# A change to a kernel

A Trainium2 kernel in raw Bass. Each change is traced through the code before it is run; then its result is given, and at the end why.

## The inputs

From the reference program:

~~~python
kernel_name = 'mk_gnn_preln_d2_gnn_r8_34df1c'
~~~

The reference program's inputs, by name, type and shape:

~~~text
x: float32 [12500, 128]
src: int32 [200000]
dst: int32 [200000]
edge_attr_128: float32 [200000, 128]
edge_weight1: float32 [200000, 1]
L0_gnn_eps: float32 [1]
L0_gnn_W1: float32 [128, 128]
L0_gnn_b1: float32 [128]
L0_gnn_W2: float32 [128, 128]
L0_gnn_b2: float32 [128]
L1_gnn_gamma: float32 [128]
L1_gnn_beta: float32 [128]
L1_gnn_Wt: float32 [256, 128]
L1_gnn_bt: float32 [128]
L1_gnn_Wq: float32 [128, 128]
L1_gnn_bq: float32 [128]
L1_gnn_Wk: float32 [128, 128]
L1_gnn_bk: float32 [128]
L1_gnn_Wv: float32 [128, 128]
L1_gnn_bv: float32 [128]
~~~

## The kernel

This version passes the check below. Parts that the changes do not touch are left out, as marked.

~~~python
from contextlib import ExitStack
import numpy as np
import concourse.bass as bass
from concourse import mybir
from concourse.alu_op_type import AluOpType as ALU
F32 = mybir.dt.float32
I32 = mybir.dt.int32
BF16 = mybir.dt.bfloat16
ACT = mybir.ActivationFunctionType
AX = mybir.AxisListType
P = 128
D = 128
N = 12500
E = 200000
WIN = 40
SUB = 2
BLOCK = P * SUB
BPC = 8
CHUNK = BPC * BLOCK
COLS = BPC * SUB
NCH = -(-E // CHUNK)
NBLK = NCH * BPC
QUADS = COLS // 4
CW = BPC * WIN
# ... lines 25 to 27 left out
TILES = -(-(N + WIN) // P)
NP = TILES * P
PARTS = 4
WIDE = 96
QSPAN = SPAN - WIN + WIDE
# ... lines 33 to 37 left out
PB = 112
KB = NBLK // PB
# ... lines 40 to 46 left out
MT = 2
MW = MT * P
STEPS = 7
assert (NCH - MID_PEEL) % 4 == 2 and 2 ** STEPS >= NCH and NCH * P == NP and NP >= MW
assert TILES % (2 * GT) == 0 and NBLK % PB == 0 and NCH % 4 == 2 and HALF <= 512
def wait(eng, sem, value):
    if isinstance(value, int) and value <= 0:
        return
    eng.wait_ge(sem, value)
# ... lines 56 to 62 left out
def engine_loop(eng, start, end):
    return eng.bass.Fori(start, end, engines=[eng.engine], hint_back_edge=True, head_slot={eng.engine: 0})
class Chunk:
    def __init__(self, base, n):
        self.j, self.k = n % 2, n % 4
        self.c = n if base is None else 4 * base + n
        self.h = n // 2 if base is None else 2 * base + n // 2
        self.g = n // 4 if base is None else base + n // 4
        self.last = base is None and n == NCH - 1
        self.at = n if base is None else None
        self.base, self.n = base, n
        self.two_before = (n - 2) % 4, (n - 2) // 4 + 1 if base is None else base + (n - 2) // 4 + 1
# ... lines 75 to 84 left out
def over_stages(eng, step, deep=4, peel=PEEL, ahead=0):
    def at(base, n):
        step(*(Chunk(base, n - k) if base is not None or 0 <= n - k < NCH else None for k in range(-ahead, deep)))
# ... lines 88 to 96 left out
def build_gnn(nc, a):
    with ExitStack() as ctx:
        def sb(name, shape, dt=F32):
            return ctx.enter_context(nc.sbuf_tensor(name, shape, dt))
# ... lines 101 to 103 left out
        qk = nc.dram_tensor("qk_cols", [D, NW], F32, kind="Internal").ap()
        ck = nc.dram_tensor("qk_bias_cols", [1, NW], F32, kind="Internal").ap()
        fades = nc.dram_tensor("fades", [2, SPAN], F32, kind="Internal").ap()
        first = nc.dram_tensor("first_starts", [1, NBLK + NCH], F32, kind="Internal").ap()
        g = {
            "acc": sb("acc", [P, NW]),
            "ident": sb("ident", [P, P]),
            "ones": sb("ones", [P, P]),
            "iota": sb("iota", [P, WIN]),
# ... lines 113 to 120 stand in the diff
            "pos": sb("pos", [1, NCH], I32),
            "idx0": sb("idx0", [P, COLS], I32),
            "rows_init": sb("rows_init", [33, 1]),
            "ln_eps": sb("ln_eps", [P, 1]),
# ... lines 125 to 130 stand in the diff
        with nc.sbuf_tensor("rows", [33, NW], F32) as rows:
            g["rows"] = rows
            attention_sweeps(nc, a, g, arow, qk, ck, fades, first, res, span)
class Stage:
    def __init__(self, nc, ctx, name):
        self.nc, self.ctx, self.name, self.sems = nc, ctx, name, []
    def sb(self, name, shape, dt=F32):
        return self.ctx.enter_context(self.nc.sbuf_tensor(f"{self.name}_{name}", shape, dt))
    def two(self, name, shape, dt=F32):
# ... lines 140 to 153 left out
        at = 0
# ... lines 155 to 161 left out
def head(nc, a, g, first, qk, ck, raw0, raw1, idx, weights):
    with ExitStack() as ctx:
        st = Stage(nc, ctx, "head")
        iota_i = st.sb("iota_i", [P, WIN], I32)
        tiles_i = st.sb("tiles_i", [1, NCH], I32)
# ... lines 167 to 171 left out
        by_block = st.sb("by_block", [PB, KB, BLOCK], I32)
        by_edge = st.sb("by_edge", [P, NBLK, SUB], I32)
        low, high = st.sb("low_p", [PB, KB]), st.sb("high_p", [PB, KB])
        low_row, high_row, wide = (st.sb(x, [1, NBLK]) for x in ("low_row", "high_row", "wide"))
        chunk_low, latest = st.sb("chunk_low", [1, NCH]), st.sb("latest", [1, NCH])
        steps_i, steps = st.sb("steps_i", [1, NCH], I32), st.sb("steps", [1, NCH])
# ... lines 178 to 192 left out
        def _(sp):
# ... lines 194 to 196 left out
            sp.dma_start(by_edge[:, :, :], a["dst_cols"].rearrange("p (b s) -> p b s", s=SUB)).then_inc(dst_in, 16)
# ... lines 198 to 210 left out
        def _(gp):
            gp.memset(g["ident"][:, :], 0.0).then_inc(zeroed, 1)
            gp.iota(iota_i[:, :], pattern=[[1, WIN]], base=0, channel_multiplier=0).then_inc(iota_ready, 1)
            gp.iota(tiles_i[:, :], pattern=[[P, NCH]], base=0, channel_multiplier=0).then_inc(iota_ready, 1)
            gp.iota(steps_i[:, :], pattern=[[MW, NCH]], base=0, channel_multiplier=0).then_inc(steps_ready, 1)
            gp.wait_ge(zeroed, 1)
            gp.affine_select(out=g["ident"][:, :], in_=g["ident"][:, :], compare_op=ALU.not_equal, fill=1.0,
                             base=0, pattern=[[-1, P]], channel_multiplier=1).then_inc(identity_ready, 1)
# ... lines 219 to 224 left out
        def _(act):
            act.wait_ge(ones_ready, 1)
            act.activation(g["acc"][:, :], g["ones"][:, 0:1].to_broadcast([P, NW]), ACT.Copy, scale=0.0).then_inc(acc_ready, 1)
            act.wait_ge(acc_ready, 1)
        @block.vector
        def _(v):
            v.memset(zero[:, :], 0.0).then_inc(zero_ready, 1)
            v.memset(g["ones"][:, :], 1.0).then_inc(ones_ready, 1)
# ... lines 233 to 240 left out
            v.tensor_scalar(g["eps1"][:, :], g["eps1"][:, :], 1.0, None, ALU.add).then_inc(float_ready, 1)
# ... lines 242 to 255 left out
            v.tensor_scalar(latest[:, :], chunk_low[:, :], float(SPAN - WIN), None, ALU.add).then_inc(latest_ready, 1)
            v.tensor_copy(start[0:1, NBLK:NBLK + NCH], chunk_low[:, :]).then_inc(start_ready, 1)
            v.wait_ge(latest_ready, 1)
            v.tensor_tensor(by_chunk(start[0:1, 0:NBLK]), by_chunk(low_row[:, :]),
                            latest[:, :].unsqueeze(2).to_broadcast([1, NCH, BPC]), ALU.min).then_inc(start_ready, 1)
            v.wait_ge(start_ready, 2)
            v.tensor_tensor(wide[:, :], high_row[:, :], start[0:1, 0:NBLK], ALU.subtract).then_inc(tables_ready, 1)
# ... lines 263 to 265 left out
            v.tensor_scalar(ahead[0:1, 0:NCH - 1], lows[0:1, 1:NCH], float(-MW), 0.0, ALU.add, ALU.max).then_inc(judged, 1)
# ... lines 267 to 281 left out
            v.tensor_tensor(g["spots"][0][:, :], lag[STEPS % 2][:, at:], steps[:, :], ALU.add).then_inc(lagged, 1)
            v.tensor_reduce(three[0:1, 0:1], falls[0:1, 0:NCH - 1], AX.X, ALU.max).then_inc(judged, 1)
            v.wait_ge(tables_ready, 3)
            v.tensor_scalar(three[0:1, 1:2], widest[:, :], float(1 - WIN), None, ALU.add).then_inc(judged, 1)
            v.wait_ge(lagged, STEPS + 2)
            v.tensor_scalar(three[0:1, 2:3], g["spots"][0][0:1, NCH - 1:NCH], -1.0, float(NP - MW),
                            ALU.mult, ALU.add).then_inc(judged, 1)
# ... lines 289 to 291 left out
            v.tensor_scalar(again[:, :], reach[:, :], 0.0, float(WIN), ALU.is_gt, ALU.mult).then_inc(judged, 1)
            v.wait_ge(judged, 12)
            v.tensor_tensor(g["span"][0:1, 0:1], widest[:, :], again[:, :], ALU.add).then_inc(judged, 1)
# ... lines 295 to 299 left out
        def _(pe):
            pe.wait_ge(identity_ready, 1)
            def turn(column, out, ready, turned):
                pe.wait_ge(ready, 1)
                for k in range(KB):
                    at = 512 * (k // 4) + PB * (k % 4)
                    mm = pe.matmul(out[0:1, at:at + PB], column[:, k:k + 1], g["ident"][0:PB, 0:PB], start=True, stop=True)
                mm.then_inc(turned, 1)
            turn(low, low_ps, low_ready, low_turned)
            turn(high, high_ps, high_ready, high_turned)
def next_windows(v, g, w, capped, bank):
    half = NBLK // 2
# ... lines 312 to 314 left out
    v.tensor_copy(g["base"][:, :], capped[:, :]).then_inc(w["tables"], 1)
    v.tensor_tensor(g["offset"][:, :].rearrange("p (c b) -> p c b", b=BPC),
                    capped[:, 0:NBLK].rearrange("p (c b) -> p c b", b=BPC),
                    capped[:, NBLK:NBLK + NCH].unsqueeze(2).to_broadcast([1, NCH, BPC]),
                    ALU.subtract).then_inc(w["tables"], 1)
    v.tensor_scalar(g["start"][:, :], g["start"][:, :], float(WIN), None, ALU.add).then_inc(w["tables"], 1)
    v.wait_ge(w["spread"], 2)
    for k in range(2):
        v.tensor_tensor(g["rel"][:, k * half:(k + 1) * half, :], g["dst"][:, k * half:(k + 1) * half, :],
                        bank[k][:, 0:half].unsqueeze(2).to_broadcast([P, half, SUB]),
# ... lines 325 to 328 left out
def spread_starts(pe, g, w, capped, bank):
    half = NBLK // 2
    pe.wait_ge(w["capped"], 1)
    for k in range(2):
        pe.matmul(bank[k][:, 0:half], g["ones"][0:1, :], capped[:, k * half:(k + 1) * half],
                  start=True, stop=True).then_inc(w["spread"], 1)
    pe.wait_ge(w["tables"], 7)
def spot(eng, reg, g, c):
    eng.load([reg], g["pos"][0:1, bass.ds(c, 1)])
    return eng.snap(reg, min_val=0, max_val=NP - MW)
def onehot_op(v, g, out, c, op=ALU.is_equal):
    rel = g["rel"][:, bass.ds(c * BPC, BPC), :].rearrange("p b s -> p (b s)")
    return v.tensor_tensor(out[:, :, :], g["iota"][:, :].unsqueeze(1).to_broadcast([P, COLS, WIN]),
                           rel.unsqueeze(2).to_broadcast([P, COLS, WIN]), op)
def load_bases(eng, regs, g, c):
    eng.load(regs, g["base"][0:1, bass.ds(c * BPC, BPC)])
def load_span(eng, reg, g, c):
    eng.load([reg], g["base"][0:1, bass.ds(NBLK + c, 1)])
def load_offsets(eng, regs, g, c):
    eng.load(regs, g["offset"][0:1, bass.ds(c * BPC, BPC)])
def window(eng, reg):
    return eng.snap(reg, min_val=0, max_val=N)
def inside(eng, reg):
    return eng.snap(reg, min_val=0, max_val=SPAN - WIN)
def moment_buffers(st, g, name, tiles=MT):
# ... lines 354 to 364 left out
def deviation(act, m, s, c, g, tiles=MT):
# ... lines 366 to 374 left out
def hold(gp, g, held, c):
    wait(gp, held, c)
    gp.tensor_tensor(g["spare"][0:1, 0:1], g["ones"][0:1, 0:1], g["ones"][0:1, 0:1], ALU.mult).then_inc(held, 1)
def gather_chunk(gp, idx, rows, out, done, op=ALU.bypass, cols=range(COLS)):
    for k in cols:
        gp.indirect_dma_start(out=out[:, k, :], out_offset=None, in_=rows[:, :], compute_op=op,
                              in_offset=bass.IndirectOffsetOnAxis(ap=idx[:, k:k + 1], axis=0)).then_inc(done, 16)
def gin_sweeps(nc, a, g, h0, first, res, arow, qk, ck):
    with ExitStack() as ctx:
        st = Stage(nc, ctx, "gin")
        W = {k: st.sb("w_" + k, [P, D]) for k in ("W1", "W2", "Wt", "Wq", "WkT", "b2", "bt")}
        col = {k: st.sb("c_" + k, [P, 1]) for k in ("b1", "bq", "bk", "gamma", "beta")}
        raw0, raw1 = st.sb("raw0", [P, COLS, D]), st.sb("raw1", [P, AHEAD, D])
        idx = [st.sb(f"idx{k}", [P, COLS], I32) for k in range(4)]
# ... lines 389 to 393 left out
        span = nc.values_load(g["span"][0:1, 0:1], min_val=0, max_val=N + WIN)
        hs = [st.sb(f"hs{k}", [P, COLS, D]) for k in range(4)]
        xg, hg = ([st.sb(f"{x}{u}", [P, GT, D]) for u in range(4)] for x in ("xg", "hg"))
        h0n, zT = st.sb("n_h0", [P, MT, D]), st.sb("n_zT", [P, MW])
        mg = [moment_buffers(st, g, f"mg{u}", GT) for u in range(2)]
        mr, m0 = moment_buffers(st, g, "mr", COLS), moment_buffers(st, g, "m0")
        hot = st.two("hot", [P, COLS, WIN])
        x, r, A = st.two("x", [P, MT, D]), st.two("r", [P, MT, D]), st.two("A", [P, MT, D])
        u, hT, q = st.sb("n_u", [P, MW]), st.sb("n_hT", [P, MW]), st.sb("n_q", [P, MW])
        y, x1, h2, hn = (st.sb("n_" + k, [P, MT, D]) for k in ("y", "x1", "h2", "hn"))
# ... lines 404 to 408 left out
        t_ps, a_ps = ta_bank[:, 0:MW], ta_bank[:, MW:2 * MW]
        q_ps, k_ps, c_ps = qk_bank[:, 0:MW], qk_bank[:, MW:2 * MW], c_bank[0:1, 0:MW]
        z_ps = c_bank[:, MW:2 * MW]
        bank = [qk_bank, c_bank]
        capped = hs[3][0:1, :, :].rearrange("p k d -> p (k d)")[:, 0:NBLK + NCH]
        w = {"capped": st.sem("w_capped"), "tables": st.sem("w_tables"), "spread": st.sem("w_spread")}
        held, lists_again = st.sem("held"), st.sem("lists_again")
        idx_in, gathered = ([st.sem(f"{k}_{n}") for n in range(4)] for k in ("idx_in", "gathered"))
        x_in, r_out, a_out, q_out = st.sem2("x_in"), st.sem2("r_out"), st.sem2("a_out"), st.sem2("q_out")
        hot_ready, sums_ready, added = st.sem("hot_ready"), st.sem("sums_ready"), st.sem("added")
# ... lines 419 to 422 left out
        names = ("h0n", "z_ps", "zT", "u_ps", "u_sb", "y_ps", "y_sb", "x1", "h2", "r", "hn", "t_ps", "hT", "a_ps", "a_sb",
# ... lines 424 to 445 left out
        rows_at = lambda rows, at: rows[bass.ds(at, MW), :].rearrange("(t p) d -> p t d", p=P)
        with nc.Fori(0, span + 1, WIN):
            with nc.Block() as block:
                @block.sync
                def _(sp):
# ... lines 451 to 453 left out
                    def first_lists():
                        for m in range(NCH - 4, NCH):
                            sp.wait_ge(gathered[m % 4], landed(Chunk(None, m)))
                        for n in range(1, 5):
                            sp.dma_start(idx[n % 4][:, :], src[n]).then_inc(lists_again, 16)
                    def step(a1, f, p0, p1, p2, r4, a5):
                        if a1 and (a1.at is None or a1.at > 4):
                            wait(sp, gathered[a1.k], landed(Chunk(a1.base, a1.n - 4)))
                            sp.dma_start(idx[a1.k][:, :], src[bass.ds(a1.c, 1)].rearrange("a p k -> p (a k)")).then_inc(idx_in[a1.k], 16)
# ... lines 463 to 469 left out
                        if f and f.at is not None and f.at < len(groups):
                            for G in groups[f.at]:
                                node_rows(G)
                        if a5:
# ... lines 474 to 480 left out
                            sp.dma_start(qk[:, bass.ds(at, MW)], kq[m.j][:, :]).then_inc(q_out[m.j], 16)
                            wait(sp, s["c_sb"], m.c + 1)
                            sp.dma_start(ck[:, bass.ds(at, MW)], cq[m.j][:, :]).then_inc(q_out[m.j], 16)
# ... lines 484 to 498 left out
                def _(gp):
                    def step(f, bk, p1, p2, r4, a5):
                        if f and f.at != 0:
# ... lines 502 to 509 left out
                            gather_chunk(gp, idx[f.k], a["x"] if f.at is not None and f.at < RAW else h0, hs[f.k], gathered[f.k],
# ... lines 511 to 513 left out
                def _(pe):
                    spread_starts(pe, g, w, capped, bank)
                    def add_rows(bk):
                        c, j = bk.c, bk.j
                        wait(pe, gathered[bk.k], landed(bk))
                        if bk.at is not None and bk.at < RAW:
                            pe.wait_ge(rows_normed, COLS * (bk.at + 1))
                        wait(pe, hot_ready, c + 1)
                        wait(pe, added, (c - 1) * BPC)
                        for b in range(BPC):
                            for k in range(b * SUB, (b + 1) * SUB):
                                mm = pe.matmul(sums[j][:, b * WIN:(b + 1) * WIN], hs[bk.k][:, k, :], hot[j][:, k, :],
                                               start=(k % SUB == 0), stop=(k % SUB == SUB - 1))
                        mm.then_inc(sums_ready, 1)
                    def first_product(m):
                        at = spot(pe, u_reg, g, m.c)
                        wait(pe, added, (m.c + 1) * BPC)
                        wait(pe, s["u_sb"], m.c)
                        pe.matmul(u_ps, W["W1"][:, :], g["acc"][:, bass.ds(at, MW)], start=True, stop=False)
                        wait(pe, s["zT"], m.c + 1)
                        pe.matmul(u_ps, W["W1"][:, :], zT[:, :], start=False, stop=True).then_inc(s["u_ps"], 1)
                    def turn_own(m):
                        wait(pe, s["h0n"], (m.c + 1) * MT)
                        wait(pe, s["zT"], m.c)
                        for t in range(MT):
                            mm = pe.transpose(z_ps[:, t * P:(t + 1) * P], h0n[:, t, :], g["ident"][:, :])
                        mm.then_inc(s["z_ps"], 1)
                    def second_product(m):
                        wait(pe, s["u_sb"], m.c + 1)
                        wait(pe, s["y_sb"], m.c)
                        for t in range(MT):
                            mm = pe.matmul(y_ps[:, t * P:(t + 1) * P], u[:, t * P:(t + 1) * P], W["W2"][:, :],
                                           start=True, stop=True)
                        mm.then_inc(s["y_ps"], 1)
                    def turn(m):
                        wait(pe, s["hn"], (m.c + 1) * MT)
                        wait(pe, s["hT"], m.c)
                        for t in range(MT):
                            mm = pe.transpose(t_ps[:, t * P:(t + 1) * P], hn[:, t, :], g["ident"][:, :])
                        mm.then_inc(s["t_ps"], 1)
                    def by_source(m):
                        wait(pe, s["hT"], m.c + 1)
                        wait(pe, s["a_sb"], m.c)
                        for t in range(MT):
                            mm = pe.matmul(a_ps[:, t * P:(t + 1) * P], hT[:, t * P:(t + 1) * P], W["Wt"][:, :],
                                           start=True, stop=True)
                        mm.then_inc(s["a_ps"], 1)
# ... lines 561 to 581 left out
                def _(act):
# ... lines 583 to 602 left out
                    def norm0(m):
                        wait(act, s0["shift"], m.c + 1)
                        wait(act, s["z_ps"], m.c)
                        for t in range(MT):
# ... lines 607 to 616 left out
                    def affine(m):
                        wait(act, s["t_ps"], m.c + 1)
                        wait(act, s["q_ps"], m.c)
                        act.activation(hT[:, :], t_ps, ACT.Identity, bias=col["beta"][:, 0:1],
# ... lines 621 to 630 left out
                    def norm1(m):
                        wait(act, s1["shift"], m.c + 1)
                        wait(act, s["r"], m.c)
                        for t in range(MT):
                            act.activation(h2[:, t, :], x1[:, t, :], ACT.Relu, bias=m1["shift"][:, t:t + 1],
                                           scale=m1["rstd"][:, t:t + 1]).then_inc(s["h2"], 1)
                    def norm2(m):
                        wait(act, s2["shift"], m.c + 1)
                        wait(act, s["t_ps"], m.c)
                        for t in range(MT):
                            act.activation(hn[:, t, :], h2[:, t, :], ACT.Identity, bias=m2["shift"][:, t:t + 1],
                                           scale=m2["rstd"][:, t:t + 1]).then_inc(s["hn"], 1)
                    def step(f, bk, p1, p2, r4, a5):
# ... lines 644 to 663 left out
                        if bk and bk.at is not None and bk.at < RAW:
                            edge_rows(bk.at)
                        if f and f.at is not None and f.at < len(groups):
# ... lines 667 to 674 left out
                def _(v):
# ... lines 676 to 683 left out
                    def edge_rows(n):
                        wait(v, gathered[n % 4], landed(Chunk(None, n)))
# ... lines 686 to 688 left out
                    def own(m):
                        wait(v, x_in[m.j], 16 * (m.h + 1))
                        moments(v, [x[m.j][:, k, :] for k in range(MT)], m0, s0, m.c, w["tables"])
                    def residual(m):
                        wait(v, s["y_ps"], m.c + 1)
                        v.tensor_tensor(y[:, :, :], y_ps.rearrange("p (t d) -> p t d", t=MT),
                                        W["b2"][:, :].unsqueeze(1).to_broadcast([P, MT, D]), ALU.add).then_inc(s["y_sb"], 1)
                        wait(v, s["r"], m.c)
                        wait(v, s["y_sb"], m.c + 1)
                        v.scalar_tensor_tensor(out=x1[:, :, :], in0=y[:, :, :], scalar=0.0, in1=x[m.j][:, :, :],
                                               op0=ALU.max, op1=ALU.add).then_inc(s["x1"], 1)
                        wait(v, s["x1"], m.c + 1)
                        moments(v, [x1[:, k, :] for k in range(MT)], m1, s1, m.c, w["tables"])
                    def sources(m):
                        wait(v, a_out[m.j], 16 * m.h)
                        wait(v, s["a_ps"], m.c + 1)
                        v.tensor_tensor(A[m.j][:, :, :], a_ps.rearrange("p (t d) -> p t d", t=MT),
                                        W["bt"][:, :].unsqueeze(1).to_broadcast([P, MT, D]), ALU.add).then_inc(s["a_sb"], 1)
                    def renorm(m):
                        wait(v, s["h2"], (m.c + 1) * MT)
                        moments(v, [h2[:, k, :] for k in range(MT)], m2, s2, m.c, w["tables"])
                        wait(v, r_out[m.j], 16 * m.h)
                        v.tensor_tensor(r[m.j][:, :, :], x1[:, :, :], h2[:, :, :], ALU.add).then_inc(s["r"], 1)
                    def add_sums(bk):
                        load_bases(v, dve_regs, g, bk.c)
                        for b in range(BPC):
                            at = window(v, dve_regs[b])
# ... lines 716 to 719 left out
                            wait(v, added, bk.c * BPC + b)
                            v.tensor_tensor(g["acc"][:, bass.ds(at, WIN)], g["acc"][:, bass.ds(at, WIN)],
                                            sums[bk.j][:, b * WIN:(b + 1) * WIN], ALU.add).then_inc(added, 1)
                    def step(f, bk, p1, p2, r4, a5):
# ... lines 724 to 730 left out
                        if p1:
                            wait(v, s["h2"], p1.c * MT)
# ... lines 733 to 737 left out
                        if bk:
                            wait(v, s["h0n"], bk.c * MT)
                            scales(v, m0, s0, bk.c)
                        if p1:
                            wait(v, s["hn"], p1.c * MT)
                            scales(v, m2, s2, p1.c)
                        if bk and bk.at is not None and bk.at < RAW:
                            edge_rows(bk.at)
                        if f and f.at is not None and f.at < len(groups):
# ... lines 747 to 755 left out
                    v.wait_ge(added, NCH * BPC)
            st.renew()
        return span
def attention_sweeps(nc, a, g, arow, qk, ck, fades, first, res, span):
    with ExitStack() as ctx:
        st = Stage(nc, ctx, "attention")
        acc, rows = g["acc"], g["rows"]
        wgt = st.two("wgt", [P, COLS])
        idx = st.two("idx", [P, COLS], I32)
        t = [st.sb(f"t{k}", [P, COLS, D]) for k in range(4)]
# ... lines 766 to 771 stand in the diff
        qw, cw = st.two("qw", [P, QSPAN]), st.two("cw", [P, SPAN])
        zeros = st.sb("zeros", [1, QSPAN], BF16)
        miss, attn = st.sb("miss", [P, COLS, WIN]), st.sb("attn", [P, COLS])
        biased = st.sb("biased", [P, COLS, WIN])
        masked = st.two("masked", [P, COLS, WIN])
        xm = st.sb("xm", [P, CW])
        bm = st.sb("bm", [2 * WIN, BPC // 2])
        mdiff, fade = st.sb("mdiff", [1, SPAN]), st.two("fade", [P, SPAN])
        e_hot = st.two("e_hot", [P, COLS, WIDE])
        pre_ps, t_ps = st.ps("pre_ps"), st.ps("t_ps")
        sc_ps = st.ps("sc_q", (P, 1024))
        xm_bank, row_bank = st.ps("xm_bank"), st.ps("row_bank")
        sum_ps, tot_ps = st.ps("sum_ps"), st.ps("tot_ps")
        bank = [xm_bank, row_bank]
        end_ps = xm_bank[:, 0:MT * (D + 1)].rearrange("p (t n) -> p t n", t=MT)
        w = {"capped": st.sem("w_capped"), "tables": st.sem("w_tables"), "spread": st.sem("w_spread")}
        held = st.sem("held")
        rr_in, o_out = st.sem2("rr_in"), st.sem2("o_out")
        idx_in, qw_in, fade_in, fade_out = (st.sem2(x) for x in ("idx_in", "qw_in", "fade_in", "fade_out"))
        gathered = [[st.sem(f"gathered_{k}_{q}") for q in range(QUADS)] for k in range(4)]
        ev_in, edge_in = st.sem2("ev_in"), g["edge_in"]
        wgt_in = st.sem2("wgt_in")
# ... lines 794 to 800 stand in the diff
            (nc.sync, "att_sp"), (nc.vector, "att_last"), (nc.vector, "att_mid")))
        rr_reg, o_reg, end_reg = (e.alloc_register(x) for e, x in (
            (nc.sync, "att_rr"), (nc.sync, "att_out"), (nc.scalar, "att_end")))
        block_regs = [nc.vector.alloc_register(f"att_block{b}") for b in range(BPC)]
        pe_regs = [[nc.tensor.alloc_register(f"att_pe{k}_{b}") for b in range(BPC)] for k in range(4)]
        half = COLS // 2
        rows_at = lambda rows, at: rows[bass.ds(at, MW), :].rearrange("(t p) d -> p t d", p=P)
        start_in, cleared, rows_ready = g["start_in"], g["cleared"], g["rows_ready"]
        capped = t[3][0:1, :, :].rearrange("p k d -> p (k d)")[:, 0:NBLK + NCH]
        nc.sync.wait_ge(g["start_out"], 16)
        nc.sync.dma_start(g["start"][:, :], first).then_inc(start_in, 16)
        nc.scalar.activation(rows[:, :], g["ones"][0:33, 0:1].to_broadcast([33, NW]), ACT.Copy,
# ... lines 813 to 819 left out
        for j in range(2):
            nc.vector.memset(e_hot[j][:, :, :], 0.0).then_inc(cleared, 1)
# ... lines 822 to 826 left out
        nc.vector.wait_ge(start_in, 16)
        with nc.Fori(0, span + 1, WIN):
            with nc.Block() as block:
                @block.sync
                def _(sp):
                    def loads(f):
                        c, h, j = f.c, f.h, f.j
                        if f.at == 0:
                            sp.wait_ge(w["tables"], 7)
# ... lines 836 to 843 stand in the diff
                            sp.dma_start(evT[half][:, :],
                                         a["edge_attr_cols"][bass.ds(c, 1), :, half * CHUNK // 2:(half + 1) * CHUNK // 2].rearrange(
# ... lines 846 to 856 stand in the diff
                        wait(sp, fade_out[j], 16 * (h + 1))
                        sp.dma_start(fade[j][:, :], fades[j:j + 1, :].to_broadcast([P, SPAN])).then_inc(fade_in[j], 16)
                    def own_rows(e):
                        at = spot(sp, rr_reg, g, e.c)
                        wait_alone(sp, w["tables"], o_out[e.j], 16 * e.h)
                        sp.dma_start(rr[e.j][:, :, :], rows_at(res, at)).then_inc(rr_in[e.j], 16)
                    def store(e):
                        at = spot(sp, o_reg, g, e.c)
                        wait_alone(sp, w["tables"], o_out[1 - e.j], 16 * (e.h + e.j))
                        wait(sp, s["end_sum"], e.c + 1)
                        sp.dma_start(rows_at(a["out"], at), rr[e.j][:, :, :]).then_inc(o_out[e.j], 16)
                    def step(f, mid, late, last, c4, c5, c6):
# ... lines 869 to 880 left out
                def _(gp):
                    def step(f, bk):
                        if f:
# ... lines 884 to 886 left out
                            wait(gp, s["t_used"], PARTS * (f.c - 3))
                            hold(gp, g, held, f.c)
                            for q in range(QUADS):
                                gather_chunk(gp, g["idx0"] if f.at == 0 else idx[f.j], arow, t[f.k], gathered[f.k][q],
                                             cols=range(4 * q, 4 * q + 4))
                    over_chunks(gp, step)
                @block.tensor
                def _(pe):
                    spread_starts(pe, g, w, capped, bank)
# ... lines 896 to 902 stand in the diff
                        if q % 2 == 0:
                            wait(pe, ev_in[q // 2], 16 * (c + 1))
                        pe.matmul(pre_ps[:, :], w_edge[:, :], evT[q // 2][:, 512 * (q % 2):512 * (q % 2 + 1)],
# ... lines 906 to 912 stand in the diff
                        mm.then_inc(s["t_ps"], 1)
                    def scores(f, q):
                        c, h, j = f.c, f.h, f.j
                        if q == 0:
                            wait(pe, qw_in[j], 32 * (h + 1))
                            wait(pe, s["biased"], BPC * c)
                        for n in range(4 * q, 4 * q + 4):
                            if n % SUB == 0:
                                off = inside(pe, pe_regs[f.k][n // SUB])
                            o = 512 * (n // half) + (n % half) * WIN
                            mm = pe.matmul(sc_ps[:, o:o + WIDE], tT[q % 2][:, (n % 4) * P:(n % 4 + 1) * P],
                                           qw[j][:, bass.ds(off, WIDE)], start=True, stop=True)
                        mm.then_inc(s["sc_q"], 1)
# ... lines 926 to 933 stand in the diff
                        mm.then_inc(s["xm_ps"], 1)
# ... lines 935 to 973 stand in the diff
                        mm.then_inc(s["end_ps"], 1)
                    def step(f, mid, late, last, e):
                        if f:
                            load_offsets(pe, pe_regs[f.k], g, f.c)
                            turn_rows(f, 0)
                        if mid:
                            turn_scores(mid)
                        if f:
# ... lines 982 to 984 left out
                        if mid:
                            spread_maxima(mid)
# ... lines 987 to 995 left out
                            turn_gelu(f, 3)
                            scores(f, 3)
                        if mid:
                            spread_running(mid)
                        if late:
                            sums(late)
                    over_stages(pe, step, 5, 2 * PEEL)
                @block.scalar
# ... lines 1004 to 1011 stand in the diff
                        act.activation(t[f.k][:, 4 * q:4 * q + 4, :].rearrange("p k d -> p (k d)"), t_ps[:, :],
                                       ACT.Copy).then_inc(s["t_sb"], 1)
                    def exps(bk):
                        c, h, j = bk.c, bk.h, bk.j
                        wait(act, s["mdiff"], c + 1)
                        wait(act, fade_out[1 - j], 16 * (h + j))
                        act.activation(fade_row[:, :], mdiff[:, :], ACT.Exp).then_inc(s["fade"], 1)
                        wait(act, s["below"], BPC * (c + 1))
                        wait(act, s["sums_ps"], c - 1)
                        act.activation(e_hot[j][:, :, 0:WIN], masked[j][:, :, :], ACT.Exp).then_inc(s["e_hot"], 1)
                        wait(act, s["fade"], c + 1)
                        wait(act, fade_in[j], 16 * h)
                        wait(act, s["sadded"], c - 1)
                        act.dma_start(fades[j:j + 1, :], fade_row[:, :]).then_inc(fade_out[j], 16)
# ... lines 1026 to 1034 stand in the diff
                        for k in range(MT):
                            act.activation(end_ps[:, k, 0:D], end_ps[:, k, 0:D], ACT.Gelu,
                                           scale=rden[:, k:k + 1]).then_inc(s["end_gelu"], 1)
                    def step(f, mid, late, last, e):
                        if f:
                            gelu(f, 0)
                            gelu(f, 1)
                            copy_t(f, 0)
                            gelu(f, 2)
                            copy_t(f, 1)
                            gelu(f, 3)
                        if e:
                            end_gelu(e)
# ... lines 1048 to 1050 left out
                        if mid:
                            exps(mid)
# ... lines 1053 to 1056 left out
                def _(v):
                    next_windows(v, g, w, capped, bank)
                    by_b = lambda x: x.rearrange("p (b s) n -> p b s n", s=SUB)
                    win3 = lambda x: x.rearrange("p (b n) -> p b n", n=WIN)
# ... lines 1061 to 1063 left out
                    def score(f):
                        c, h, j = f.c, f.h, f.j
                        load_offsets(v, block_regs, g, c)
                        for b in range(BPC):
                            off = inside(v, block_regs[b])
# ... lines 1069 to 1071 left out
                            if b % (BPC // 2) == 0:
                                wait(v, s["sc_q"], QUADS * c + (QUADS // 2 if b == 0 else QUADS))
                            cols, o = slice(b * SUB, (b + 1) * SUB), 512 * (b * SUB // half) + b * SUB % half * WIN
                            v.tensor_tensor(biased[:, cols, :], sc_ps[:, o:o + SUB * WIN].rearrange("p (s n) -> p s n", s=SUB),
                                            cw[j][:, bass.ds(off, WIN)].unsqueeze(1).to_broadcast([P, SUB, WIN]),
                                            ALU.add).then_inc(s["biased"], 1)
                        wait(v, s["miss"], c + 1)
                        wait(v, s["biased"], BPC * (c + 1))
                        v.scalar_tensor_tensor(biased[:, :, :], miss[:, :, :], 0.0, biased[:, :, :],
                                               ALU.is_equal, ALU.mult).then_inc(s["prod"], 1)
                        wait(v, s["prod"], c + 1)
                        v.tensor_reduce(attn[:, :], biased[:, :, :], AX.X, ALU.add).then_inc(s["score"], 1)
                        wait(v, s["score"], c + 1)
                        wait(v, wgt_in[j], 16 * (h + 1))
                        v.tensor_tensor(attn[:, :], attn[:, :], wgt[j][:, :],
                                        ALU.mult).then_inc(s["attn"], 1)
                        wait(v, s["attn"], c + 1)
                        wait(v, s["e_hot"], c - 1)
                        v.scalar_tensor_tensor(masked[j][:, :, :], miss[:, :, :], -FAR,
# ... lines 1091 to 1097 stand in the diff
                        c, h, j = last.c, last.h, last.j
                        load_span(v, last_reg, g, c)
                        at = window(v, last_reg)
# ... lines 1101 to 1109 stand in the diff
                        v.tensor_tensor(nodes, nodes, sum_ps[:, 0:SPAN], ALU.add).then_inc(s["added"], 1)
                        wait(v, s["sfaded"], c + 1)
                        v.tensor_tensor(total, total, tot_ps[32:33, 0:SPAN], ALU.add).then_inc(s["sadded"], 1)
# ... lines 1113 to 1119 stand in the diff
                        c = bk.c
                        load_span(v, mid_reg, g, c)
# ... lines 1122 to 1131 stand in the diff
                            wait(v, s["raised"], BPC * c + b)
                            v.tensor_tensor(some, some, row_bank[0:1, b * WIN:(b + 1) * WIN], ALU.max).then_inc(s["raised"], 1)
                        wait(v, s["raised"], BPC * (c + 1))
                        wait(v, s["fade"], c)
# ... lines 1136 to 1155 stand in the diff
                        v.reciprocal(rden[:, :], den[:, :]).then_inc(s["rden"], 1)
                    def end_sum(e):
                        wait(v, s["end_gelu"], MT * (e.c + 1))
                        wait(v, rr_in[e.j], 16 * (e.h + 1))
                        v.tensor_tensor(rr[e.j][:, :, :], end_ps[:, :, 0:D], rr[e.j][:, :, :], ALU.add).then_inc(s["end_sum"], 1)
                    def step(f, mid, late, last, e):
                        if last:
                            add_sums(last)
                        if f:
# ... lines 1165 to 1179 stand in the diff
                    v.wait_ge(s["kept"], NCH)
            st.renew()
def kernel(x, src, dst, edge_attr_128, edge_weight1, L0_gnn_eps, L0_gnn_W1, L0_gnn_b1, L0_gnn_W2, L0_gnn_b2,
           L1_gnn_gamma, L1_gnn_beta, L1_gnn_Wt, L1_gnn_bt, L1_gnn_Wq, L1_gnn_bq, L1_gnn_Wk, L1_gnn_bk,
           L1_gnn_Wv, L1_gnn_bv):
    import concourse.bacc as bacc
    from concourse.bass_utils import run_bass_kernel_spmd
    pad = NCH * CHUNK - E
    def chunked(v, fill):
        v = np.concatenate([np.asarray(v).reshape(-1), np.full(pad, fill, np.asarray(v).dtype)])
        return v.reshape(NCH, BPC, P, SUB).transpose(0, 2, 1, 3)
    dst_pad = np.concatenate([np.asarray(dst), np.full(pad, N, np.asarray(dst).dtype)])
    cols = lambda v: np.ascontiguousarray(v.transpose(1, 0, 2, 3).reshape(P, NBLK * SUB))
    edges = np.pad(np.asarray(edge_attr_128), ((0, pad), (0, 0))).reshape(NCH, BPC, P, SUB, D)
    arrays = {
# ... lines 1195 to 1197 left out
        "dst_blocks": dst_pad.reshape(NBLK, BLOCK),
# ... lines 1199 to 1214 left out
~~~

## The check

Each version is built for the chip and then run in the instruction-level simulator with its race detector on. The run must end, and the outputs must be finite and agree with the reference within bounds. A version can fail by a data race, a semaphore race, a deadlock, NaN or inf, wrong values, a read of memory that it has not written, or a refusal by the build. The simulator fills memory that was never written with NaN and refuses most reads of bytes that still belong to an earlier tile. The race detector takes semaphore waits and drains, with what follows from them, as order. Queue order serves between TensorE's matmuls and transposes, except in the row-tile case below; on another engine it does not order a compute instruction's write after an earlier compute instruction's read, whatever the distance. It also counts as data races, when nothing orders them, two engines on one PSUM bank and 32-partition quadrant, reads included; two matmuls from different row tiles of one tiling mode into one bank and quadrant; and two Pool instructions in which different Q7 cores both read or both write the same 16 partitions, the cores being counted from each operand's start partition. A wait on an engine's compute instruction covers its earlier compute instructions. Most reads of SBUF or PSUM bytes last written under another tensor's name are refused, padding included.

## Change 1, to the kernel above

~~~diff
--- before.py
+++ after.py
@@ -113,8 +113,6 @@
             "dst": sb("dst", [P, NBLK, SUB]),
             "rel": sb("rel", [P, NBLK, SUB]),
             "start": sb("start", [1, NBLK + NCH]),
-            "base": sb("base", [1, NBLK + NCH], I32),
-            "offset": sb("offset", [1, NBLK], I32),
             "span": sb("span", [1, 1], I32),
             "spots": [sb("spots_first", [1, NCH]), sb("spots_later", [1, NCH])],
             "spot": sb("spot", [1, NCH]),
@@ -125,6 +123,8 @@
             "eps1": sb("eps1", [P, 1]),
             "spare": sb("spare", [1, 1]),
         }
+        places = sb("places", [33, NBLK + NCH], I32)
+        g["base"], g["offset"] = places[0:1, :], places[32:33, 0:NBLK]
         for k in ("weights_in", "spot_ready", "raw0_in", "raw1_in", "start_out", "start_in", "cleared", "rows_ready", "edge_in"):
             g[k] = ctx.enter_context(nc.semaphore(k))
         span = gin_sweeps(nc, a, g, h0, first, res, arow, qk, ck)
@@ -766,6 +766,7 @@
         evT = [st.sb(f"evT{half}", [P, CHUNK // 2]) for half in range(2)]
         w_edge, wv, bv = st.sb("w_edge", [P, D]), st.sb("wv", [P, D + 1]), st.sb("bv", [33, D + 1])
         rr, den, rden = st.two("rr", [P, MT, D]), st.sb("den", [P, MT]), st.sb("rden", [P, MT])
+        pairs = st.sb("pairs", [P, BPC, WIN])
         tc, lines = st.sb("tc", [P, MW]), st.sb("lines", [65, SPAN])
         mnew, own_total, fade_row = lines[0:1, :], lines[32:33, 0:MW], lines[64:65, :]
         tT = st.two("tT", [P, 512])
@@ -794,7 +795,7 @@
         names = ("pre_ps", "tT_sb", "t_ps", "t_sb", "sc_q", "miss", "biased", "prod", "score", "attn", "masked", "xm", "xm_ps",
                  "bm", "bm_ps", "mold", "raised", "mnew_ps", "mdiff", "kept", "fade", "below", "e_hot",
                  "t_used", "sums_ps", "faded", "added", "sfaded", "sadded",
-                 "took", "end_ps", "den", "rden", "end_gelu", "end_sum")
+                 "pairs", "took", "end_ps", "den", "rden", "end_gelu", "end_sum")
         s = {k: st.sem("a_" + k) for k in names}
         src = a["src_chunks"]
         sp_reg, last_reg, mid_reg = (e.alloc_register(x) for e, x in (
@@ -836,8 +837,7 @@
                         load_span(sp, sp_reg, g, c)
                         k, uses = f.two_before
                         if f.at != 0:
-                            for q in range(QUADS):
-                                wait(sp, gathered[k][q], 64 * uses)
+                            wait(sp, gathered[k][QUADS - 1], 64 * uses)
                             sp.dma_start(idx[j][:, :], src[bass.ds(c, 1)].rearrange("a p k -> p (a k)")).then_inc(idx_in[j], 16)
                         for half in range(2):
                             wait(sp, s["pre_ps"], QUADS * (c - 1) + 2 * half + 2)
@@ -846,11 +846,8 @@
                                              "a d e -> d (a e)")).then_inc(ev_in[half], 16)
                         wait(sp, s["attn"], c - 1)
                         sp.dma_start(wgt[j][:, :], a["wgt_cols"][:, bass.ds(c * COLS, COLS)]).then_inc(wgt_in[j], 16)
-                        wait(sp, s["sc_q"], QUADS * (c - 1))
                         at = window(sp, sp_reg)
                         sp.dma_start(qw[j][:, :], qk[:, bass.ds(at, QSPAN)]).then_inc(qw_in[j], 16)
-                        wait(sp, s["biased"], BPC * (c - 1))
-                        at = window(sp, sp_reg)
                         sp.dma_start(cw[j][:, :], ck[:, bass.ds(at, SPAN)].to_broadcast([P, SPAN])).then_inc(qw_in[j], 16)
                     def spread_fade(bk):
                         c, h, j = bk.c, bk.h, bk.j
@@ -896,7 +893,8 @@
                     def turn_rows(f, q):
                         c, h, j = f.c, f.h, f.j
                         wait(pe, gathered[f.k][q], 64 * (f.g + 1))
-                        wait(pe, s["tT_sb"], QUADS * c + q)
+                        if q > 0:
+                            wait(pe, s["tT_sb"], QUADS * c + q)
                         for k in range(4):
                             pe.matmul(pre_ps[:, k * P:(k + 1) * P], t[f.k][:, 4 * q + k, :], g["ident"][:, :], is_transpose=True,
                                       start=(k == 0), stop=False, skip_group_check=True)
@@ -906,7 +904,8 @@
                                   start=False, stop=True, skip_group_check=True).then_inc(s["pre_ps"], 1)
                     def turn_gelu(f, q):
                         c = f.c
-                        wait(pe, s["tT_sb"], QUADS * c + q + 1)
+                        if q == QUADS - 1:
+                            wait(pe, s["tT_sb"], QUADS * (c + 1))
                         wait(pe, s["t_sb"], QUADS * c + q)
                         for k in range(4):
                             mm = pe.transpose(t_ps[:, k * P:(k + 1) * P], tT[q % 2][:, k * P:(k + 1) * P], g["ident"][:, :])
@@ -926,8 +925,6 @@
                     def turn_scores(bk):
                         c = bk.c
                         wait(pe, s["xm"], c + 1)
-                        wait(pe, s["bm"], c)
-                        wait(pe, s["end_sum"], c - 3)
                         for k in range(BPC // 2):
                             mm = pe.transpose(xm_bank[0:2 * WIN, k * P:(k + 1) * P], xm[:, k * 2 * WIN:(k + 1) * 2 * WIN],
                                               g["ident"][:, :])
@@ -935,39 +932,36 @@
                     def spread_maxima(bk):
                         c = bk.c
                         wait(pe, s["bm"], c + 1)
-                        wait(pe, s["below"], BPC * c)
                         for k in range(BPC // 2):
-                            mm = pe.matmul(row_bank[0:1, k * 2 * WIN:(k + 1) * 2 * WIN], bm[:, k:k + 1],
-                                           g["ident"][0:2 * WIN, 0:2 * WIN], start=True, stop=True)
+                            mm = pe.transpose(row_bank[0:1, k * 2 * WIN:(k + 1) * 2 * WIN], bm[:, k:k + 1],
+                                              g["ident"][0:2 * WIN, 0:2 * WIN])
                         mm.then_inc(s["bm_ps"], 1)
                     def spread_running(bk):
                         wait(pe, s["raised"], BPC * (bk.c + 1))
                         pe.matmul(row_bank[:, 0:SPAN], g["ones"][0:1, :], mnew[:, :], start=True, stop=True).then_inc(s["mnew_ps"], 1)
                     def sums(bk):
                         c, h, j = bk.c, bk.h, bk.j
-                        wait(pe, s["t_sb"], QUADS * (c + 1))
                         wait(pe, s["e_hot"], c + 1)
-                        wait(pe, s["added"], c)
                         wait(pe, s["sadded"], c)
                         pe.matmul(sum_ps[:, 0:QSPAN], zeros[0:1, 0:P], zeros[:, :], start=True, stop=True, skip_group_check=True)
                         pe.matmul(tot_ps[0:33, 0:SPAN], zeros[0:1, 0:33], zeros[:, 0:SPAN], start=True, stop=True, skip_group_check=True)
-                        for b in range(BPC):
-                            off = inside(pe, pe_regs[bk.k][b])
+                        offs = [inside(pe, reg) for reg in pe_regs[bk.k]]
+                        for b, off in enumerate(offs):
                             for k in range(b * SUB, (b + 1) * SUB):
                                 mm = pe.matmul(sum_ps[:, bass.ds(off, WIDE)], t[bk.k][:, k, :], e_hot[j][:, k, :],
                                                start=False, stop=True, skip_group_check=True)
                             if (b + 1) % (BPC // PARTS) == 0:
                                 mm.then_inc(s["t_used"], 1)
-                        for b in range(BPC):
-                            off = inside(pe, pe_regs[bk.k][b])
-                            for k in range(b * SUB, (b + 1) * SUB):
-                                mm = pe.matmul(tot_ps[0:33, bass.ds(off, WIN)], g["ones"][:, 0:33], e_hot[j][:, k, 0:WIN],
-                                               start=False, stop=True, skip_group_check=True)
+                        wait(pe, s["pairs"], c + 1)
+                        for b, off in enumerate(offs):
+                            mm = pe.matmul(tot_ps[0:33, bass.ds(off, WIN)], g["ones"][:, 0:33], pairs[:, b, :],
+                                           start=False, stop=True, skip_group_check=True)
                         mm.then_inc(s["sums_ps"], 1)
                     def end_products(e):
                         c = e.c
                         wait(pe, s["took"], 2 * (c + 1))
-                        wait(pe, s["end_sum"], c)
+                        if e.at is not None and e.at >= NCH - 3:
+                            pe.wait_ge(s["end_sum"], c)
                         for k in range(MT):
                             pe.matmul(end_ps[:, k, :], tc[:, k * P:(k + 1) * P], wv[:, :], start=True, stop=False)
                             mm = pe.matmul(end_ps[:, k, :], own_total[:, k * P:(k + 1) * P], bv[32:33, :], start=False, stop=True)
@@ -1004,8 +998,6 @@
                 def _(act):
                     def gelu(f, q):
                         wait(act, s["pre_ps"], QUADS * f.c + q + 1)
-                        wait(act, s["t_ps"], QUADS * f.c + q - 1)
-                        wait(act, s["sc_q"], QUADS * f.c + q - 1)
                         act.activation(tT[q % 2][:, :], pre_ps[:, :], ACT.Gelu).then_inc(s["tT_sb"], 1)
                     def copy_t(f, q):
                         wait(act, s["t_ps"], QUADS * f.c + q + 1)
@@ -1026,9 +1018,8 @@
                     def take(e):
                         at = spot(act, end_reg, g, e.c)
                         wait(act, s["end_ps"], e.c)
-                        wait(act, s["added"], e.c + 1)
+                        wait(act, s["sadded"], e.c + 1)
                         act.activation(tc[:, :], acc[:, bass.ds(at, MW)], ACT.Copy).then_inc(s["took"], 1)
-                        wait(act, s["sadded"], e.c + 1)
                         act.activation(own_total[:, :], rows[32:33, bass.ds(at, MW)], ACT.Copy).then_inc(s["took"], 1)
                     def end_gelu(e):
                         wait(act, s["rden"], e.c + 1)
@@ -1091,7 +1082,6 @@
                                                attn[:, :].unsqueeze(2).to_broadcast([P, COLS, WIN]),
                                                ALU.mult, ALU.add).then_inc(s["masked"], 1)
                         wait(v, s["masked"], c + 1)
-                        wait(v, s["xm_ps"], c)
                         x = by_b(masked[j][:, :, :])
                         v.tensor_tensor(win3(xm[:, :]), x[:, :, 0, :], x[:, :, 1, :], ALU.max).then_inc(s["xm"], 1)
                     def add_sums(last):
@@ -1101,9 +1091,7 @@
                         nodes, total = acc[:, bass.ds(at, SPAN)], rows[32:33, bass.ds(at, SPAN)]
                         wait(v, fade_in[j], 16 * (h + 1))
                         wait(v, s["took"], 2 * c)
-                        wait(v, s["added"], c)
                         v.tensor_tensor(nodes, nodes, fade[j][:, :], ALU.mult).then_inc(s["faded"], 1)
-                        wait(v, s["sadded"], c)
                         v.tensor_tensor(total, total, fade[j][32:33, :], ALU.mult).then_inc(s["sfaded"], 1)
                         wait(v, s["sums_ps"], c + 1)
                         wait(v, s["faded"], c + 1)
@@ -1113,7 +1101,6 @@
                     def block_maxima(bk):
                         c = bk.c
                         wait(v, s["xm_ps"], c + 1)
-                        wait(v, s["bm_ps"], c)
                         v.tensor_reduce(bm[:, :], xm_bank[0:2 * WIN, :].rearrange("p (k e) -> p k e", e=P), AX.X,
                                         ALU.max).then_inc(s["bm"], 1)
                     def raise_maxima(bk):
@@ -1122,10 +1109,10 @@
                         top = rows[0:1, bass.ds(window(v, mid_reg), SPAN)]
                         load_offsets(v, block_regs, g, c)
                         wait(v, s["kept"], c)
-                        wait(v, s["mnew_ps"], c)
                         v.tensor_tensor(mnew[:, :], top, top, ALU.max).then_inc(s["mold"], 1)
-                        for b in range(BPC):
-                            some = mnew[0:1, bass.ds(inside(v, block_regs[b]), WIN)]
+                        offs = [inside(v, reg) for reg in block_regs]
+                        for b, off in enumerate(offs):
+                            some = mnew[0:1, bass.ds(off, WIN)]
                             if b == 0:
                                 wait(v, s["mold"], c + 1)
                                 wait(v, s["bm_ps"], c + 1)
@@ -1136,20 +1123,24 @@
                         v.tensor_tensor(mdiff[:, :], top, mnew[:, :], ALU.subtract).then_inc(s["mdiff"], 1)
                         wait(v, s["mdiff"], c + 1)
                         v.tensor_tensor(top, top, mnew[:, :], ALU.max).then_inc(s["kept"], 1)
-                    def below_maxima(bk):
+                        return offs
+                    def below_maxima(bk, offs):
                         c, h, j = bk.c, bk.h, bk.j
-                        for b in range(BPC):
-                            off = inside(v, block_regs[b])
+                        for b, off in enumerate(offs):
                             if b == 0:
                                 wait(v, s["mnew_ps"], c + 1)
-                                wait(v, s["xm"], c + 1)
                             cols = slice(b * SUB, (b + 1) * SUB)
                             v.tensor_tensor(masked[j][:, cols, :], masked[j][:, cols, :],
                                             row_bank[:, bass.ds(off, WIN)].unsqueeze(1).to_broadcast([P, SUB, WIN]),
                                             ALU.subtract).then_inc(s["below"], 1)
+                    def pair_sums(bk):
+                        c, j = bk.c, bk.j
+                        wait(v, s["e_hot"], c + 1)
+                        wait(v, s["sums_ps"], c)
+                        e = by_b(e_hot[j][:, :, 0:WIN])
+                        v.tensor_tensor(pairs[:, :, :], e[:, :, 0, :], e[:, :, 1, :], ALU.add).then_inc(s["pairs"], 1)
                     def end_inverse(e):
                         c = e.c
-                        wait(v, s["end_gelu"], MT * c)
                         wait(v, s["end_ps"], c + 1)
                         v.tensor_scalar(den[:, :], end_ps[:, :, D], SM_EPS, None, ALU.add).then_inc(s["den"], 1)
                         wait(v, s["den"], c + 1)
@@ -1165,15 +1156,17 @@
                             misses(f)
                         if mid:
                             block_maxima(mid)
-                            raise_maxima(mid)
+                            offs = raise_maxima(mid)
                         if e:
                             end_inverse(e)
                         if mid:
-                            below_maxima(mid)
+                            below_maxima(mid, offs)
                         if e:
                             end_sum(e)
                         if f:
                             score(f)
+                        if mid:
+                            pair_sums(mid)
                     over_stages(v, step, 5, 2 * PEEL)
                     v.wait_ge(s["added"], NCH)
                     v.wait_ge(s["sadded"], NCH)
~~~

### Trace

1. Diff in order:
   - `base` and `offset` become rows 0 and 32 of `places` [33, 882] I32.
   - `pairs` [P, 8, 40] and its semaphore are added.
   - `loads` waits only for gathered quad 3, and drops its `sc_q` and `biased` waits.
   - `turn_rows`, `turn_gelu` and `gelu` lose waits over `pre_ps` and `tT`.
   - `turn_scores` and `spread_maxima` lose waits over `xm_bank` and `row_bank`; the latter uses transposes.
   - `sums` drops `t_sb` and `added`, and takes totals from `pairs`.
   - `end_products` waits for `end_sum` only in the tail; `take` waits once.
   - The vector functions drop `xm_ps`, `added`, `sadded`, `bm_ps`, `mnew_ps`, `xm` and `end_gelu` waits; `offs` is passed on; `pair_sums` is new.

2. `places`. NCH = 98 and NBLK = 784, so a row holds 882 words, 3528 bytes per partition. It replaces 3528 + 3136 bytes, and `pairs` adds 1280, so space shrinks in attention. `next_windows` writes row 0, then row 32 from two `capped` inputs that both start at partition 0, so the input quadrants agree; only the output starts elsewhere, which is legal. `load_bases`, `load_span` and `load_offsets` read what was written under `places`.

3. `loads`, gathers. Can idx[j] be overwritten while quads 0 to 2 of chunk c-2 are in flight? The Trainium skill's DMA page says DMAs on one queue do not complete in order. But SP's preceding `loads(c-1)` waited, at half 1, for `pre_ps` >= 4(c-2)+4 = 4(c-1), meaning every quad of chunk c-2. For c = 10 that is 36, chunks 0 to 8. Each of those `turn_rows` had waited for its own `gathered[k][q]`. All four quads of c-2 are covered.

4. `loads`, qw and cw. Their last readers are `scores(c-2)` and the biased ops of c-2. `attn` >= c-1 remains before both DMAs; `attn(c-2)` follows waits for `sc_q` 4(c-1) and `biased` 8(c-1). Both readers are ordered.

5. `pre_ps`. `turn_rows(c,0)` must follow gelu 3 of c-1. In the previous PE step `turn_gelu` at q = 3 waits for `tT_sb` 4c. For q > 0 the wait stands. `turn_gelu(1)` waits for `t_sb` 4c+1, copy 0, which ACT issues after gelu 1; `turn_gelu(2)` waits for copy 1, issued after gelu 2. `turn_gelu(0)` depends on `turn_rows(1)` being ahead of it, in left-out lines 982 to 984. The printed lines do not contradict it.

6. `gelu` overwrites tT[q%2]. For q = 0 and 1, `pre_ps` 4c+q+1 comes after the previous step's scores 2 and 3 on PE. The Trainium skill's tensor page states that matmuls start and complete in program order. For q = 2 and 3 the order `scores(q-2)` before `turn_rows(q)` lies in lines 982 to 995, which are left out. Three calls fit in the first gap and six, with a branch for e, in the second, which fits rows, gelu, scores triplets. No fault is shown.

7. `turn_scores(c)` in step c+1. Bank readers include `block_maxima(c-1)` and `end_sum(c-4)`. Both precede `score(c)` in DVE step c, and `xm` >= c+1 comes from that score. At c = 10, `end_sum` has reached 7. It closes for the ACT gelu too, since `end_sum` waits for it.

8. `spread_maxima(c)` overwrites `row_bank`, read by `below_maxima(c-1)`. `bm` c+1 is issued in step c+1, after step c's below ops. The transpose has input [80,1], identity [80,80], output [1,80] fp32: shapes agree, and four of them fill 320 columns of one bank.

9. `end_products(e)`, step e+4. PE has already done `turn_scores(e+3)`, whose `xm` e+4 came after `end_sum(e-1)` in DVE step e+3. That needs e+3 <= 97, so e <= 94. From e = 95 = NCH-3 the explicit wait holds. Steps without f have absolute numbers, so `e.at` is set. The boundary is exact.

10. `sums(c)`. `e_hot` c+1 is an ACT instruction of step c+1, after the t copies of step c. `sadded` >= c is issued after `added` in `add_sums`, so `sum_ps` is free as well. `take` with `sadded` c+1 covers the node add likewise.

11. `add_sums(c)`. The multiply reads acc and rows that chunk c-1 added. `took` >= 2c needs `take(c-1)`, which waited for `sadded` c. Both read-after-write cases are covered.

12. Vector removals:
    - xm before rewrite: `block_maxima(c-1)` in the same step waited for `xm_ps` c.
    - bm: `raise_maxima(c-1)` waited for `bm_ps` c.
    - mnew: `below_maxima(c-1)` waited for `mnew_ps` c, and `kept` c stands.
    - masked, read by the xm op: `xm_ps` c+1 came through PE's wait on `xm`.
    - den and rden: `end_sum(c-1)` waited for `end_gelu` 2c, itself after `rden` c.

13. `offs`. `block_regs` are loaded in `raise_maxima` and next in `score(f)`; between lie only `end_inverse` and `below_maxima`. On PE the four register sets rotate: set c%4 is reloaded at step c+4, while `sums(c)` runs at c+2. No value is stale.

14. `pair_sums(c)`, step c+1. It reads `e_hot` after its wait and writes `pairs` after `sums_ps` c, chunk c-1 consumed. `exps(c+2)` overwrites `e_hot` after `sums_ps` c+1, which followed PE's `pairs` c+1. Values: the ones-product over e0+e1 equals the sum of two products. All 8 blocks by 40 columns are written before the read.

15. Could this new wait deadlock? At step c+1, DVE waits for `sums(c-1)` on PE, which needs `pairs` c (DVE step c), `e_hot` c and `sadded` c-1 (start of this DVE step). `exps(c)` needs `below` and `mdiff`, earlier in the same DVE step, and `sums_ps` c-1. First trip: `sums_ps` 0. Last, c = 97: `sums(96)` runs in the same drain step. No cycle.

16. Weighing: every removed wait has a printed substitute except two orders in the unprinted PE step. The riskiest new access is the idx overwrite after quad 3 only, closed by `wait(sp, s["pre_ps"], QUADS * (c - 1) + 2 * half + 2)` one chunk earlier. A pass is forecast.

Verdict before the run: it passes the check (chance of passing: 86 in 100).

### Result

The version passed the check. It also gave the right result on a Trainium2 chip.

## Why change 1 passed

A near version failed with a data race:

~~~text
PsumBankConflict: PSUM bank conflict (core 0): PE WRITE(attention_xm_bank) and the earlier DVE READ(attention_xm_bank) both use PSUM bank 4, partitions 0-31, and nothing orders them: the earlier instruction is DVE instruction #7631 and engine PE is only synchronized with DVE instructions through #7630.
Prior Instruction I-14239 : DVE TensorTensor wait:S[attention_rr_in_0]>=768 out=[dt.float32@attention_rr0_set:[[256, 128], [1, 256]]] in=[dt.float32@attention_xm_bank_set:[[512, 128], [129, 2], [1, 128]], dt.float32@attention_rr0_set:[[256, 128], [1, 256]]] op=AluOpType.add  update:S[attention_a_end_sum]++1
[cut]
~~~

From that version to this one:

~~~diff
--- before.py
+++ after.py
@@ -961,4 +961,6 @@
                         c = e.c
                         wait(pe, s["took"], 2 * (c + 1))
+                        if e.at is not None and e.at >= NCH - 3:
+                            pe.wait_ge(s["end_sum"], c)
                         for k in range(MT):
                             pe.matmul(end_ps[:, k, :], tc[:, k * P:(k + 1) * P], wv[:, :], start=True, stop=False)
~~~

The easiest place to break was the reuse of `attention_xm_bank` by `end_products`, whose `end_ps` lies in that bank. The old `wait(pe, s["end_sum"], c)` ran for every chunk. Until e = 94 it was redundant: in PE step e+4, `turn_scores(e+3)` waits for `xm` >= e+4, and that `xm` is issued in DVE step e+3 by `score`, after `end_sum(e-1)`. NCH = 98, so chunk e+3 exists only up to e = 94. From e = 95 = NCH-3 there is no `turn_scores`, and `pe.wait_ge(s["end_sum"], c)` keeps the order.

The near version lacks exactly that wait and the `if` line above it. The DVE read in its message waits for `attention_rr_in_0` >= 768 = 16 * 48, so h = 47, slot 0, chunk 94. The PE write is `end_products(95)`, the first chunk with no covering `turn_scores`: on PE, `turn_scores(97)`, the last one, runs before `end_products(94)`, whose result this read takes. `took` >= 192 does not help through `sadded` >= 96: `add_sums(95)` opens DVE step 98, and `end_sum(94)` comes later in it. PE was ordered through #7630, and the read is #7631.

The deciding rule is in the check and the message: two engines on one PSUM bank and quadrant must be ordered. The PSUM page of the Trainium skill states the same hazard for the chip. This version ran correctly there; the near version's chip run is not run.

The trace in hindsight. The forecast was right. Step 9 decided it, and its boundary recounts exactly: e = 94 is covered by chunk 97, and e = 95 needs the wait. Step 1 is false in "`take` waits once": it still waits for `end_ps` >= e.c and `sadded` >= e.c + 1, two waits. Step 16 is false in "except two orders in the unprinted PE step": for chunk 97 the dropped `t_sb` wait also rests on ACT copies 2 and 3, in left-out lines. Earlier chunks are covered by the printed `turn_gelu(f, 3)` of the next chunk. Step 13 is false in "between lie only `end_inverse` and `below_maxima`": `end_sum(e)` also runs before `score(f)`, but it loads no register, so the conclusion stands. Steps 5, 6 and 10 rested partly on left-out lines, and step 6 guessed how calls fit the gaps. The simulator pass settles these orders for the checker.

To carry over. When a semaphore wait in a staged pipeline is dropped because another stage's wait implies it, check the drain steps, where that stage no longer runs, and find the first chunk left without cover.
